# A change to a kernel

A Trainium2 kernel in raw Bass. Each change is traced through the code before it is run; then its result is given, and at the end why.

## The inputs

From the reference program:

~~~python
kernel_name = 'mk_perceiver_d1_seqx_r4_73dd31'
~~~

The reference program's inputs, by name, type and shape:

~~~text
x: float32 [1, 128, 512]
ctx_2048: float32 [1, 12544, 512]
mask_BxS2_ff1: float32 [1, 12544]
L0_xattn_Wq: float32 [512, 512]
L0_xattn_bq: float32 [512]
L0_xattn_Wk: float32 [512, 512]
L0_xattn_bk: float32 [512]
L0_xattn_Wv: float32 [512, 512]
L0_xattn_bv: float32 [512]
L0_xattn_Wqf: float32 [64, 32]
L0_xattn_Wkf: float32 [64, 32]
L0_xattn_Wo: float32 [512, 512]
L0_xattn_bo: float32 [512]
L0_attn_w_qkv: float32 [1536, 512]
L0_attn_w_swiglu: float32 [4096, 512]
L0_attn_w_out: float32 [512, 2048]
L0_ffn_w_router: float32 [2, 512]
L0_ffn_w_fc: float32 [2, 2048, 512]
L0_ffn_w_proj: float32 [2, 512, 2048]
~~~

## The kernel

This version passes the check below. Parts that the changes do not touch are left out, as marked.

~~~python
import concourse.bass as bass
from concourse import mybir
from contextlib import ExitStack
P = 128
D = 512
KC = D // P
NH = 16
HD = D // NH
FD = 64
NF = NH * FD
S_CTX = 12544
HALF = 256
# ... lines 13 to 17 left out
NT = S_CTX // P
GRP = P // HD
GF = GRP * FD
NPAIR = NF // P
PAIR = 2 * HD
# ... lines 23 to 26 left out
DEN_EPS = 1e-8
CUM_EPS = 1e-6
GK, GQ, GV = 0, 1, 2
GG, GU, GD = (3, 5, 7, 10), (4, 6, 9, 11), (8, 12, 13, 14)
GF_, GP = (15, 16, 17, 19, 21, 23, 25, 27), (18, 20, 22, 24, 26, 28, 29, 30)
# ... lines 32 to 34 left out
RAWS, HIS = 11, 8
EARLY = SLOTS_EARLY * KC * D
PIECE = 1024
# ... lines 38 to 46 stand in the diff
    return (g + 3) % RAWS
def perceiver_kernel(nc, x_in, ctx_in, mask_in, wq_in, bq_in, wk_in, bk_in, wv_in, bv_in, bdq_in, bdk_in,
                     bo_in, wo_in, wr_in, stream_in, ident_in, tri_in, out):
    f32, f32r = mybir.dt.float32, mybir.dt.float32r
    ALU, ACT, AX = mybir.AluOpType, mybir.ActivationFunctionType, mybir.AxisListType
    ctx = ExitStack()
    with ctx:
        def sb(name, shape, dt=f32, where=ctx):
            return where.enter_context(nc.sbuf_tensor(name, shape, dt))
        def sem(name):
            return ctx.enter_context(nc.semaphore(name))
# ... lines 58 to 61 left out
        x_sb = sb("x_sb", [P, D])
        ident = sb("ident", [P, P])
        mask = sb("mask", [P, NT])
        bias_cols = sb("bias_cols", [P, 2 * KC])
        qf_T = sb("qf_T", [P, NPAIR, P])
        ksum_acc = sb("ksum_acc", [P, NF])
        hid_T2 = [ksum_acc[:, i * D:(i + 1) * D].rearrange("p (k t) -> p k t", k=KC) for i in range(2)]
        stat = sb("stat", [P, 32])
        moments = sb("moments", [P, 2, 6])
        half = sb("half", [P, 1])
        rms_eps = sb("rms_eps", [P, 1])
        ones = sb("ones", [P, PAIR])
        den = sb("den", [P, NH])
        rden = sb("rden", [P, NH])
# ... lines 76 to 80 left out
        ctx_raw = sb("ctx_raw", [P, KC, HALF], f32, phase)
# ... lines 82 to 90 left out
        v_2 = sb("v_2", [P, 2, NPAIR, 2, PAIR], f32r, phase)
        phase.close()
        scope = ExitStack()
        kv_parts = sb("kv_parts", [P, NPAIR, 2, P], f32, scope)
# ... lines 95 to 97 left out
        kv_k = sb("kv_k", [P, NPAIR, PAIR])
        ksum_k = sb("ksum_k", [P, NPAIR, PAIR])
        bv = sb("bv", [P, D])
        bo = sb("bo", [P, D])
        tri = sb("tri", [P, P])
        att = sb("att", [P, D])
        wr_2 = sb("wr_2", [P, KC, 4], f32r)
        spare = sb("spare", [P, 368])
        act_hi = sb("act_hi", [P, KC, P], f32r)
        act_lo = sb("act_lo", [P, KC, P], f32r)
        x1 = sb("x1", [P, D])
        eq = sb("eq", [P, D])
        w_hi = [sb("w_hi0", [P, KC, D], f32r)]
        gate = sb("gate", [P, 2, D])
# ... lines 112 to 122 left out
        raw_slot(8)
        w_hi += [sb("w_hi3", [P, KC, D], f32r), sb("w_hi4", [P, KC, D], f32r)]
        raw_slot(9)
# ... lines 126 to 131 stand in the diff
            if r < SLOTS_EARLY:
                return early[:, r * KC * D:(r + 1) * KC * D].rearrange("p (k n) -> p k n", k=KC)
            return raw_x[r - SLOTS_EARLY][:, :, :]
        def low(g):
            return w_lo[slot_of(g)]
        def high(g):
            return w_lo[g] if g in BEFORE else w_hi[SPLIT.index(g) % HIS]
        wexp = kv_parts[:, 0:2, :, :].rearrange("p j x f -> p (j x f)")
        wval = kv_parts[:, 2:4, :, :].rearrange("p j x f -> p (j x f)")
        rcum = kv_parts[:, 4:6, :, :].rearrange("p j x f -> p (j x f)")
# ... lines 142 to 152 left out
        def bank(name):
            return ctx.enter_context(nc.psum_tensor(name, [P, 512], f32))
        k_bank = bank("k_bank")
        v_bank = bank("v_bank")
        f_ps = [bank("f_ps0"), bank("f_ps1")]
        kv_ps = ctx.enter_context(nc.psum_tensor("kv_ps", [P, NPAIR, 2, P], f32))
        kv_bank = [kv_ps[:, 2 * b:2 * b + 2, :, :].rearrange("p a b c -> p (a b c)") for b in range(4)]
        k_first = [k_bank, v_bank, kv_bank[2], kv_bank[3]]
        k_ps, v_ps = [k_bank[:, :], v_bank[:, :]], [kv_bank[1], kv_bank[2]]
        turn_ps = [kv_bank[3], f_ps[1]]
        o_ps = [v_bank[:, 0:D // 2], kv_bank[1][:, 0:D // 2]]
# ... lines 164 to 170 stand in the diff
        wk_loaded = [sem(f"wk_loaded{i}") for i in range(3)]
        ctxa_loaded = [sem("ctxa_loaded0"), sem("ctxa_loaded1")]
        bdk_loaded = sem("bdk_loaded")
# ... lines 174 to 183 left out
        consts_set = sem("consts_set")
# ... lines 185 to 219 left out
        ksum_added = sem("ksum_added")
        kv_done = sem("kv_done")
        ksumT_done = sem("ksumT_done")
        kv_left = [sem("kv_left0"), sem("kv_left1")]
        den_left = sem("den_left")
        bv_den_ready = sem("bv_den_ready")
        kvT_done = sem("kvT_done")
        kv_k_ready = [sem("kv_k_ready0"), sem("kv_k_ready1")]
        kv_zero = sem("kv_zero")
        ksum_ready = sem("ksum_ready")
        den_done = sem("den_done")
        num_done = sem("num_done")
        act_ready = sem("act_ready")
        actT_done = sem("actT_done")
        actT_ready = sem("actT_ready")
        o_done = sem("o_done")
        squares_ready = sem("squares_ready")
        gateq_ready = sem("gateq_ready")
# ... lines 238 to 243 stand in the diff
        hidT_ready = sem("hidT_ready")
        hidT_lo_ready = sem("hidT_lo_ready")
        act_hi_ready = sem("act_hi_ready")
# ... lines 247 to 257 left out
        x1_ready = sem("x1_ready")
# ... lines 259 to 263 left out
        wk_parts = [slice(0, 1), slice(1, 2), slice(2, 4)]
        ctx0_parts = [(ctx_raw, slice(0, 2), 0), (ctx_raw, slice(2, 4), 0), (ctx_raw_b, slice(0, 2), HALF),
                      (ctx_raw_b, slice(2, 4), HALF)]
# ... lines 267 to 272 left out
        def low_half(eng, g, h):
            eng.wait_ge(w_hi_ready, 2 * SPLIT.index(g) + h + 1)
            ks = slice(2 * h, 2 * h + 2)
            return eng.tensor_tensor(low(g)[:, ks, :], raw(g)[:, ks, :], high(g)[:, ks, :].bitcast(f32),
                                     ALU.subtract)
        block = ctx.enter_context(nc.Block())
        @block.sync
        def _(sp):
# ... lines 281 to 288 left out
            sp.dma_start(x_sb[:, :], x_in).then_inc(x_loaded, 16)
            sp.dma_start(ctx_raw_b, ctx_in[1, :, :, :]).then_inc(ctxb_loaded, 16)
            sp.dma_start(ident[:, :], ident_in).then_inc(ident_loaded, 16)
# ... lines 292 to 310 left out
            sp.dma_start(bv[:, :], bv_in).then_inc(tail_small_loaded, 16)
            sp.dma_start(bo[:, :], bo_in).then_inc(tail_small_loaded, 16)
# ... lines 313 to 317 left out
            sp.wait_ge(v_done, NT)
            sp.dma_start(w_o[:, :, :], wo_in).then_inc(wo_loaded, 16)
            sp.wait_ge(f_done, JOBS * NT)
            load_group(4)
            load_group(5)
            sp.wait_ge(kv_done, NT + 1)
# ... lines 324 to 329 left out
            for b in range(2):
                cols = slice(b * D // 2, (b + 1) * D // 2)
                sp.wait_ge(out_ready, b + 1)
                sp.dma_start(out[0, :, cols], hid[:, 0, cols]).then_inc(out_stored, 16)
            sp.wait_ge(out_stored, 32)
        @block.gpsimd
        def _(pool):
# ... lines 337 to 342 stand in the diff
                                   half[:, 0:1].to_broadcast([P, m]), ALU.pow).then_inc(rstd_ready, 1)
            def split_ctx_low(g, s, t, raw=ctx_raw):
                pool.wait_ge(ctx_hi_ready, g - TILES + 1)
                cols = slice(t * P, (t + 1) * P)
                pool.tensor_tensor(ctx_lo[:, s, :, cols], raw[:, :, t % 2 * P:(t % 2 + 1) * P],
                                   ctx_hi[:, s, :, cols].bitcast(f32), ALU.subtract).then_inc(ctx_lo_ready, 1)
            def add_features(n, t, first=False):
                pool.wait_ge(kf_ready, n + 1)
                pool.wait_ge(consts_set, 3) if first else pool.wait_ge(ksum_added, n)
                pool.tensor_tensor(ksum_acc[:, :].rearrange("p (j f) -> p j f", f=P),
                                   ksum_acc[:, :].rearrange("p (j f) -> p j f", f=P), kf[:, t % 2, :, :], ALU.add)\
                    .then_inc(ksum_added, 1)
# ... lines 355 to 360 left out
            pool.wait_ge(consts_set, 3)
            rstd(1, 8, 1)
            pool.wait_ge(wv_hi_ready, 1)
            pool.tensor_tensor(wv_lo[:, KC // 2:KC, :], wv_raw[:, KC // 2:KC, :],
                               wv_hi[:, KC // 2:KC, :].bitcast(f32), ALU.subtract).then_inc(wv_lo_ready, 1)
# ... lines 366 to 376 left out
            pool.wait_ge(k_done, KC * (LAST + 1))
            pool.memset(kv_k[:, :, :], 0.0).then_inc(kv_zero, 1)
# ... lines 379 to 388 stand in the diff
                pool.tensor_tensor(stat[:, 10 + i:11 + i], stat[:, 10 + i:11 + i], rms_eps[:, :], ALU.add)\
                    .then_inc(square_eps, 1)
# ... lines 391 to 398 stand in the diff
            rstd(3, 8, 1)
        @block.scalar
        def _(act):
            act.wait_ge(consts_set, 1)
            act.activation(stat[:, 31:32], half[:, :], ACT.Copy)
# ... lines 404 to 411 left out
            def split_tile_high(s, t, raw=ctx_raw):
                act.activation(ctx_hi[:, s, :, t * P:(t + 1) * P], raw[:, :, t % 2 * P:(t % 2 + 1) * P], ACT.Copy)\
                   .then_inc(ctx_hi_ready, 1)
            def keys_high(c, s, m, src, n):
                act.wait_ge(k_done, KC * c + m + 1)
                for h in range(2):
                    rows = slice(PAIR * h, PAIR * (h + 1))
                    act.activation(keys_2[rows, s, 2 * m + h, 0:n], src[rows, 0:n], ACT.Identity,
                                   bias=bias_cols[rows, KC + m:KC + m + 1]).then_inc(k_hi_ready, 1)
            def values_high(n, t, first, bank=v_bank):
                act.wait_ge(v_done, n + 1)
                if not first:
                    act.wait_ge(kv_done, n - 1)
                act.activation(v_2[:, t % 2, :, 0, :], bank[:, :].rearrange("p (j e) -> p j e", e=PAIR),
                               ACT.Copy).then_inc(v_hi_ready, 1)
            def features_share(n, i, first):
# ... lines 428 to 431 left out
                act.activation(fb[:, i % 2, :, :], f_ps[i % 2][:, :].rearrange("p (j x f) -> p j x f", j=2, x=2)
                               [:, :, 1, :], ACT.Copy).then_inc(fb_ready, 1)
            def features_high(n, t):
                act.wait_ge(kf_ready, n + 1)
                act.activation(kf_2[:, t % 2, :, 0, :], kf[:, t % 2, :, :], ACT.Copy).then_inc(kf_hi_ready, 1)
            def features_high_half(t, b):
                act.wait_ge(kf_ready, NT - 1 if t == 0 else NT + b)
                js = slice(b * NPAIR // 2, (b + 1) * NPAIR // 2)
                act.activation(kf_2[:, t, js, 0, :], kf[:, t, js, :], ACT.Copy).then_inc(kf_hi_ready, 1)
# ... lines 441 to 469 left out
            def qkv_high(i):
                g, k = BEFORE[i // KC], i % KC
                act.activation(high(g)[:, k, :], raw(g)[:, k, :], ACT.Copy).then_inc(qkv_hi_ready, 1)
# ... lines 473 to 479 left out
            def split_wk_high(i):
                act.wait_ge(wk_loaded[i], 16)
                act.activation(wk_hi[:, wk_parts[i], :, :], wk_raw[:, wk_parts[i], :, :], ACT.Copy).then_inc(wk_hi_ready, 1)
            def split_ctx0_high(i):
                raw, ks, at = ctx0_parts[i]
                act.activation(ctx_hi[:, 0, ks, at:at + HALF], raw[:, ks, :], ACT.Copy).then_inc(ctx0_hi_ready, 1)
# ... lines 486 to 495 left out
            act.activation(bd[:, 0, :], bdk, ACT.Copy).then_inc(bd_hi_ready, 1)
            act.wait_ge(bias_loaded, 32)
            for m in range(KC):
                keys_high(0, 0, m, k_first[m], CHUNK)
                if m == 0:
                    act.wait_ge(wv_loaded, 16)
                    act.activation(wv_hi[:, :, :], wv_raw, ACT.Copy).then_inc(wv_hi_ready, 1)
# ... lines 503 to 520 left out
            def weight_high(g):
                wait_loaded(act, g)
                if SPLIT.index(g) >= HIS:
                    act.wait_ge(group_used, SPLIT[SPLIT.index(g) - HIS] + 1)
                for h in range(2):
                    weight_half(g, h)
            def weight_half(g, h):
                ks = slice(2 * h, 2 * h + 2)
                act.activation(high(g)[:, ks, :], raw(g)[:, ks, :], ACT.Copy).then_inc(w_hi_ready, 1)
            tile_before_last(NT - 2, 0)
            act.wait_ge(v_done, TILES * LAST)
            weight_half(GG[0], 0)
            tile_last(NT - 1, 1)
            weight_half(GG[0], 1)
            act.wait_ge(ksumT_done, 1)
            act.wait_ge(kv_zero, 2)
            for h in range(2):
                rows, cols = slice(FD * h, FD * (h + 1)), slice(HD * h, HD * (h + 1))
# ... lines 539 to 551 stand in the diff
            weight_high(GG[1])
            act.wait_ge(kv_done, NT + 1)
            weight_high(GU[1])
            def turned_high(n):
                for b in range(2):
                    act.wait_ge(actT_done, 2 * n - 1 + b)
                    act.activation(act_hi[:, 2 * b:2 * b + 2, :], turn_ps[b][:, 0:2 * P].rearrange("p (k t) -> p k t", k=2),
                                   ACT.Copy).then_inc(act_hi_ready, 1)
            turned_high(2)
            act.wait_ge(tail_small_loaded, 16 * 4)
            act.activation(wr_2[:, :, 0:2], w_router[:, :, :], ACT.Copy).then_inc(wr_hi_ready, 1)
            act.wait_ge(group_used, GK + 1)
            act.activation(eq[:, :], k_ps[1], ACT.Square, scale=D ** -0.5, accum_out=stat[:, 10:11])\
               .then_inc(squares_ready, 1)
# ... lines 566 to 571 stand in the diff
               .then_inc(squares_ready, 1)
            act.activation(stat[:, 30:31], half[:, :], ACT.Sigmoid)
            act.wait_ge(squares_ready, 2)
            act.wait_ge(rms_ready, 2)
            act.activation(eq[:, :], k_ps[0], ACT.Sigmoid, scale=stat[:, 11:12]).then_inc(gateq_ready, 1)
            weight_high(GG[2])
            turned_high(3)
            weight_high(GD[0])
            def hidden_turned(n):
                act.wait_ge(hidT_done, n + 1)
                t = hid_hi[n % 2][:, :, :] if n in DOWNS else hid_T2[n % 2]
                act.activation(t, f_ps[n % 2][:, :].rearrange("p (k t) -> p k t", k=KC), ACT.Copy)\
                   .then_inc(hidT_ready, 1)
            nd = DFF // D
            for n in range(nd):
# ... lines 587 to 594 stand in the diff
                if n:
                    hidden_turned(n - 1)
                for g in ((), (GU[3], GD[1]), GF_[0:1], ())[n]:
                    weight_high(g)
            hidden_turned(nd - 1)
            for g in GF_[2:4]:
                weight_high(g)
            turned_high(4)
            def expert_high(n):
                act.wait_ge(group_used, GF_[n] + 1)
                if n >= 2:
                    act.wait_ge(hid_ready, nd + n - 1)
                act.activation(gate[:, n % 2, :], k_ps[n % 2], ACT.Copy, scale=0.5)\
                   .then_inc(fc_half_ready, 1)
            act.wait_ge(logit_neg_ready, 1)
            act.activation(logit[:, 3:5], logit[:, 0:2], ACT.Exp, bias=logit[:, 2:3]).then_inc(expl_ready, 1)
            for n in range(2 * nd):
# ... lines 612 to 618 stand in the diff
        def _(pe):
            def three(out_ps, st_hi, st_lo, mv_hi, mv_lo, start, stop, **kw):
                pe.matmul(out_ps, st_lo, mv_hi, start=start, stop=False, **kw)
                pe.matmul(out_ps, st_hi, mv_lo, start=False, stop=False, **kw)
                return pe.matmul(out_ps, st_hi, mv_hi, start=False, stop=stop, **kw)
            def keys_0(m, b, first=False):
                cols = slice(b * HALF, (b + 1) * HALF)
                for k in range(KC):
                    if first and k % 2 == 0:
                        pe.wait_ge(ctx0_lo_ready, 2 * b + k // 2 + 1)
                    last = three(k_first[m][:, cols], wk_hi[:, m, k, :], wk_lo[:, m, k, :], ctx_hi[:, 0, k, cols],
                                 ctx_lo[:, 0, k, cols], k == 0, k == KC - 1)
# ... lines 631 to 642 left out
            def value_step(n, s, t, k, bank=v_bank):
# ... lines 644 to 685 left out
            def key_values(n, t, first=False):
# ... lines 687 to 690 left out
                last.then_inc(kv_done, 1)
            def key_value(j, t, start, stop):
                return pe.matmul(kv_ps[:, j, :, :].rearrange("p x f -> p (x f)"),
                                 v_2[:, t % 2, j, :, :].rearrange("p x e -> p (x e)"),
                                 kf_2[:, t % 2, j, :, :].rearrange("p x f -> p (x f)"),
                                 start=start, stop=stop, skip_group_check=True)
            def feature_sums(part, b):
                for j in range(b * NPAIR // 2, (b + 1) * NPAIR // 2):
                    last = pe.matmul(v_bank[:, j * PAIR:(j + 1) * PAIR],
                                     kf[:, 1, j, :] if part else ksum_acc[:, j * P:(j + 1) * P], ones[:, :],
                                     start=part == 0 and j == 0, stop=part == 1, skip_group_check=True)
                return last
# ... lines 703 to 722 left out
            def period_last(c, s):
                n = TILES * c
                for t in range(LAST_TILES):
# ... lines 726 to 740 stand in the diff
                last.then_inc(ksumT_done, 1)
                pe.wait_ge(v_lo_ready, NT)
                for b in range(2):
                    pe.wait_ge(kf_lo_ready, NT + 1 + b)
                    for j in range(b * NPAIR // 2, (b + 1) * NPAIR // 2):
                        last = key_value(j, 1, False, True)
                    last.then_inc(kv_done, 1)
            def keep_warm(n, by=None, of=None):
                for _ in range(n):
                    pe.matmul(k_bank[:, :], ident[:, :] if by is None else by, x_sb[:, :] if of is None else of,
                              start=True, stop=True)
            def transposes(ps, src):
                for k in range(KC):
                    last = pe.transpose(ps[:, k * P:(k + 1) * P], src[:, k * P:(k + 1) * P], ident[:, :])
# ... lines 755 to 767 left out
            def wait_high(g):
                if g in BEFORE:
                    pe.wait_ge(qkv_hi_ready, KC * BEFORE.index(g) + KC)
                else:
                    pe.wait_ge(w_hi_ready, 2 * SPLIT.index(g) + 2)
            def hi_hi(g, ps, x, cols, start, turned=0):
# ... lines 774 to 783 left out
            def lo_hi(g, ps, x, cols, stop, turned=0):
                for k in range(KC):
                    if turned and k % 2 == 0:
                        pe.wait_ge(actT_ready, 2 * turned - 1 + k // 2)
                    last = pe.matmul(ps, x[:, k, :], high(g)[:, k, cols], start=False, stop=stop and k == KC - 1)
                return last
            full = slice(0, D)
            def group(g, ps, turned=0):
                hi_hi(g, ps, act_hi, full, True, turned)
                hi_lo(g, ps, act_hi, full)
                lo_hi(g, ps, act_lo, full, True, turned).then_inc(group_used, 1)
            pe.wait_ge(consts_set, 3)
            keep_warm(3, ksum_acc[:, 0:P], ksum_acc[:, 0:D])
# ... lines 797 to 800 left out
            for m in range(KC):
                keys_0(m, 1, m == 0)
                if m == 0:
                    pe.wait_ge(ident_loaded, 16)
                    pe.wait_ge(z0_ready, 2)
                    transposes(f_ps[0], z0).then_inc(z0T_done, 1)
            pe.wait_ge(z0T_ready, 1)
            pe.wait_ge(wq_loaded, 32)
            for m in range(KC):
                for k in range(KC):
                    last = pe.matmul(f_ps[1][:, m * P:(m + 1) * P], wq[:, k, m * P:(m + 1) * P],
# ... lines 812 to 818 left out
            period(LAST - 3, 1)
            period(LAST - 2, 0)
            period(LAST - 1, 1, HALF)
# ... lines 822 to 848 stand in the diff
                    for k in (0, 1):
# ... lines 850 to 858 stand in the diff
            turn(2, att, turn_ps)
            group(GK, k_ps[1], 2)
            def key_sum(b):
                pe.wait_ge(expk_ready, b + 1)
                pe.matmul(key_sum_ps[b], tri[:, :], wexp[:, halves[b]], start=True, stop=True).then_inc(cum_done, 1)
# ... lines 864 to 872 left out
            for b in range(2):
                cols = slice(b * D // 2, (b + 1) * D // 2)
                hi_hi(GV, val_ps[b], act_hi, cols, True)
# ... lines 876 to 888 stand in the diff
                if n >= 2:
                    pe.wait_ge(hidT_ready, n - 1)
                if n - 2 in DOWNS:
                    pe.wait_ge(hidT_lo_ready, DOWNS.index(n - 2) + 1)
                transposes(f_ps[n % 2], hid[:, n % 2, :]).then_inc(hidT_done, 1)
# ... lines 894 to 938 left out
            for n in range(2 * nd + 2):
                if n == 0:
# ... lines 941 to 948 left out
                    lo_hi(GF_[0], k_ps[0], act_lo, full, True).then_inc(group_used, 1)
# ... lines 950 to 961 left out
        def _(dve):
            links = [0]
            def link(ins):
                links[0] += 1
                ins.then_inc(chain, 1)
                dve.wait_ge(chain, links[0])
            def moments_of(src):
                link(dve.bn_stats(stat[:, 0:6], src))
                link(dve.bn_aggr(stat[:, 6:8], stat[:, 0:6]))
                dve.tensor_scalar(stat[:, 8:9], stat[:, 7:8], LN_EPS, None, ALU.add).then_inc(var_ready, 1)
            def normed(n, dst, src, ready):
                dve.wait_ge(rstd_ready, n)
                for cols in halves:
                    dve.tensor_scalar(dst[:, cols], src[:, cols], stat[:, 6:7], stat[:, 8:9],
                                      ALU.subtract, ALU.mult).then_inc(ready, 1)
# ... lines 977 to 985 left out
            def values_low(n, t, bank=v_bank):
                dve.wait_ge(v_hi_ready, n + 1)
                dve.tensor_tensor(v_2[:, t % 2, :, 1, :], bank[:, :].rearrange("p (j e) -> p j e", e=PAIR),
                                  v_2[:, t % 2, :, 0, :].bitcast(f32), ALU.subtract).then_inc(v_lo_ready, 1)
            def features_sum(n, t, i, first):
                if i == 0 and not first:
                    dve.wait_ge(ksum_added, n - 1)
                    dve.wait_ge(kf_lo_ready, n - 1)
                dve.wait_ge(fb_ready, JOBS * n + i + 1)
                dve.tensor_tensor(kf[:, t % 2, 2 * i:2 * i + 2, :],
                                  f_ps[i % 2][:, :].rearrange("p (j x f) -> p j x f", j=2, x=2)[:, :, 0, :],
                                  fb[:, i % 2, :, :], ALU.add).then_inc(fsum_ready, 1)
# ... lines 998 to 1002 left out
            def features_low(n, t):
                dve.wait_ge(kf_hi_ready, n + 1)
                dve.tensor_tensor(kf_2[:, t % 2, :, 1, :], kf[:, t % 2, :, :], kf_2[:, t % 2, :, 0, :].bitcast(f32),
                                  ALU.subtract)\
                   .then_inc(kf_lo_ready, 1)
            def features_low_half(t, b):
                js = slice(b * NPAIR // 2, (b + 1) * NPAIR // 2)
                dve.wait_ge(kf_hi_ready, NT - 1 + 2 * t + b)
                dve.tensor_tensor(kf_2[:, t, js, 1, :], kf[:, t, js, :], kf_2[:, t, js, 0, :].bitcast(f32),
                                  ALU.subtract).then_inc(kf_lo_ready, 1)
            def masked_features_last(b):
                js = slice(b * NPAIR // 2, (b + 1) * NPAIR // 2)
                dve.wait_ge(fsum_ready, JOBS * (NT - 1) + 2 * b + 2)
                dve.tensor_scalar(kf[:, 1, js, :], kf[:, 1, js, :], 0.0, mask[:, NT - 1:NT], ALU.max, ALU.mult)\
                   .then_inc(kf_ready, 1)
            def tile(n, t, first=False, keys=()):
                features_sum(n, t, 0, first)
                if not (first and t == 0):
                    features_low(n - 1, t - 1)
                features_sum(n, t, 1, False)
# ... lines 1023 to 1025 left out
                for i in range(2, JOBS):
                    features_sum(n, t, i, False)
# ... lines 1028 to 1030 left out
            def low_pieces(a, b):
                for g, h in PIECES[a:b]:
                    low_half(dve, g, h).then_inc(w_lo_ready, 1)
            def tile_before_last(n, t):
                features_sum(n, t, 0, False)
                features_low(n - 1, 1)
                for i in (1, 2):
                    features_sum(n, t, i, False)
                values_low(n, t)
                features_sum(n, t, 3, False)
# ... lines 1041 to 1052 stand in the diff
                features_low_half(1, 1)
            def qkv_low(i):
                g, k = BEFORE[i // KC], i % KC
                dve.wait_ge(qkv_hi_ready, i + 1)
                dve.tensor_tensor(low(g)[:, k, :], raw(g)[:, k, :], high(g)[:, k, :].bitcast(f32), ALU.subtract)\
# ... lines 1058 to 1065 left out
            def queries_out():
                for b in range(2):
                    dve.wait_ge(qf_done, b + 1)
                    dve.tensor_scalar(qf_T[:, 4 * b:4 * b + 4, :], kv_bank[b].rearrange("p (k t) -> p k t", k=4),
                                      0.0, None, ALU.max).then_inc(qf_ready, 1)
            def wk_low(i):
                dve.wait_ge(wk_hi_ready, i + 1)
                dve.tensor_tensor(wk_lo[:, wk_parts[i], :, :], wk_raw[:, wk_parts[i], :, :],
                                  wk_hi[:, wk_parts[i], :, :].bitcast(f32), ALU.subtract).then_inc(wk_lo_ready, 1)
            def ctx0_low(i):
                raw, ks, at = ctx0_parts[i]
                dve.wait_ge(ctx0_hi_ready, i + 1)
                dve.tensor_tensor(ctx_lo[:, 0, ks, at:at + HALF], raw[:, ks, :],
                                  ctx_hi[:, 0, ks, at:at + HALF].bitcast(f32), ALU.subtract).then_inc(ctx0_lo_ready, 1)
# ... lines 1080 to 1085 left out
            moments_of(x_sb[:, :])
            ctx0_low(2)
            ctx0_low(3)
            normed(1, z0, x_sb[:, :], z0_ready)
            dve.wait_ge(bd_hi_ready, 1)
            dve.tensor_tensor(bd[:, 1, :], bdk, bd[:, 0, :].bitcast(f32), ALU.subtract)\
# ... lines 1092 to 1095 left out
            dve.tensor_copy(z0_T, f_ps[0][:, :].rearrange("p (k t) -> p k t", k=KC)).then_inc(z0T_ready, 1)
            dve.wait_ge(wv_hi_ready, 1)
            dve.tensor_tensor(wv_lo[:, 0:KC // 2, :], wv_raw[:, 0:KC // 2, :],
                              wv_hi[:, 0:KC // 2, :].bitcast(f32), ALU.subtract).then_inc(wv_lo_ready, 1)
# ... lines 1100 to 1102 left out
            for m in range(KC):
                last = dve.tensor_scalar(q_T[:, m, :], f_ps[1][:, m * P:(m + 1) * P], bias_cols[:, m:m + 1],
                                         None, ALU.add)
# ... lines 1106 to 1115 left out
            period(LAST - 3, 1, pieces=3)
            qkv_low(3 * KC - 1)
            period(LAST - 2, 0)
# ... lines 1119 to 1130 stand in the diff
                parts = f_ps[b][:, :].rearrange("p (j x e) -> p j e x", j=4, x=2)
                for h in range(2):
# ... lines 1133 to 1152 stand in the diff
                    if n == 1:
                        dve.wait_ge(actT_done, b + 1)
                        dve.tensor_copy(act_T[:, ks, :], src).then_inc(actT_ready, 1)
                    else:
                        dve.wait_ge(act_hi_ready, 2 * (n - 2) + b + 1)
# ... lines 1158 to 1187 stand in the diff
                dve.scalar_tensor_tensor(out=wval[:, cols], in0=val_ps[b], scalar=stat[:, 9:10], in1=wexp[:, cols],
                                         op0=ALU.mult, op1=ALU.mult).then_inc(wval_ready, 1)
            def gated(b):
                link(dve.tensor_tensor(rcum[:, halves[b]], rcum[:, halves[b]], eq[:, halves[b]], ALU.mult))
# ... lines 1192 to 1200 stand in the diff
                gated(b)
                attended(b)
            low_pieces(6, 7)
            turned(3)
            nd = DFF // D
            def hidden_low(n):
                dve.wait_ge(hidT_ready, n + 1)
                dve.tensor_tensor(hid_lo[n % 2][:, :, :], f_ps[n % 2][:, :].rearrange("p (k t) -> p k t", k=KC),
# ... lines 1209 to 1215 stand in the diff
                e = gate[:, n % 2, :]
                link(dve.tensor_tensor(e, k_ps[n % 2], e, ALU.mult))
                if before_up[n]:
                    low_pieces(*before_up[n])
                dve.wait_ge(group_used, GU[n] + 1)
                dve.tensor_tensor(hid[:, n % 2, :], v_ps[n % 2], e, ALU.mult).then_inc(hid_ready, 1)
                if n:
                    hidden_low(n - 1)
            low_pieces(21, 26)
            def half_wait(g):
                def wait(b):
                    if b == 0:
                        dve.wait_ge(half_done, 1 if g == GD[-1] else 2)
# ... lines 1229 to 1234 stand in the diff
            low_pieces(26, 27)
            dve.wait_ge(logit_done, 1)
            dve.wait_ge(rstd_ready, 3)
            dve.tensor_tensor(stat[:, 13:14], stat[:, 8:9], stat[:, 8:9], ALU.mult)
            link(dve.tensor_scalar(logit[:, 0:2], v_ps[0][:, 0:2], stat[:, 8:9], None, ALU.mult))
            link(dve.scalar_tensor_tensor(out=logit[:, 0:2], in0=v_ps[0][:, 2:4], scalar=stat[:, 8:9], in1=logit[:, 0:2],
                                          op0=ALU.mult, op1=ALU.add))
            link(dve.tensor_reduce(logit[:, 2:3], logit[:, 0:2], AX.X, ALU.max))
            dve.tensor_scalar(logit[:, 2:3], logit[:, 2:3], -1.0, None, ALU.mult).then_inc(logit_neg_ready, 1)
            dve.wait_ge(expl_ready, 1)
            link(dve.tensor_reduce(logit[:, 5:6], logit[:, 3:5], AX.X, ALU.add))
            link(dve.reciprocal(logit[:, 5:6], logit[:, 5:6]))
            link(dve.tensor_scalar(logit[:, 3:5], logit[:, 3:5], logit[:, 5:6], stat[:, 13:14], ALU.mult, ALU.mult))
            link(dve.tensor_tensor(logit[:, 6:7], logit[:, 3:4], logit[:, 4:5], ALU.is_ge))
            link(dve.tensor_scalar(logit[:, 7:8], logit[:, 6:7], -1.0, 1.0, ALU.mult, ALU.add))
            link(dve.tensor_tensor(logit[:, 6:8], logit[:, 6:8], logit[:, 3:5], ALU.mult))
            for n in range(2 * nd):
                e = n // nd
                dve.wait_ge(fc_half_ready, n + 1)
                h = gate[:, n % 2, :]
                link(dve.tensor_tensor(h, k_ps[n % 2], h, ALU.max))
                dve.scalar_tensor_tensor(out=hid[:, n % 2, :], in0=h, scalar=logit[:, 6 + e:7 + e], in1=h,
# ... lines 1257 to 1263 stand in the diff
                dve.tensor_tensor(hid[:, 0, cols], x1[:, cols], half_ps[b], ALU.add).then_inc(out_ready, 1)
def kernel(**inputs):
    import numpy as np
# ... lines 1267 to 1272 left out
    def blocks(w, heads):
        b = np.zeros((HD * heads, FD * heads), w.dtype)
        for h in range(heads):
            b[HD * h:HD * (h + 1), FD * h:FD * (h + 1)] = w.T
# ... lines 1277 to 1283 left out
    for gs, ws in (((GQ, GK, GV), [by_in(w) for w in (wq, wk, wv)]),
                   (GG, [by_in(w) for w in np.split(w_g, len(GG))]), (GU, [by_in(w) for w in np.split(w_u, len(GU))]),
                   (GD, [w_out[:, n * KC:(n + 1) * KC] for n in range(len(GD))]), (GF_, fc), (GP, proj)):
        for g, w in zip(gs, ws):
            stream[g] = w.reshape(P, 2, PIECE).transpose(1, 0, 2)
    arrays = {
        "x": a["x"][0],
        "ctx": a["ctx_2048"][0].reshape(NH_CTX, HALF, KC, P).transpose(0, 3, 2, 1),
        "mask": a["mask_BxS2_ff1"][0].reshape(NT, P).T,
# ... lines 1293 to 1315 left out
~~~

## The check

Each version is built for the chip and then run in the instruction-level simulator with its race detector on. The run must end, and the outputs must be finite and agree with the reference within bounds. A version can fail by a data race, a semaphore race, a deadlock, NaN or inf, wrong values, a read of memory that it has not written, or a refusal by the build. The simulator fills memory that was never written with NaN and refuses most reads of bytes that still belong to an earlier tile.

## Change 1, to the kernel above

~~~diff
--- before.py
+++ after.py
@@ -38,9 +38,9 @@
 NPIECE = NG_EARLY * KC * D // PIECE
 STAGE = EARLY - 8 * PIECE
 BEFORE = [GK, GQ, GV]
-SPLIT = [GG[0], GU[0], GG[1], GU[1], GG[2], GD[0], GU[2], GG[3], GU[3], GD[1], GD[2], *GF_[0:6], GP[3],
-         GF_[6], GP[4], GF_[7], *GP[5:8]]
-FIRST = 3
+SPLIT = [GG[0], GU[0], GG[1], GU[1], GG[2], GD[0], GU[2], GG[3], GU[3], GD[1], GD[2], *GF_[0:5], GP[2],
+         GF_[5], GP[3], GF_[6], GP[4], GF_[7], *GP[5:8]]
+FIRST = 2
 PIECES = [(g, h) for g in SPLIT for h in range(2)]
 DOWNS = [0, 1, 2, *range(DFF // D + FIRST, 3 * DFF // D)]
 def slot_of(g):
@@ -126,6 +126,10 @@
         w_hi += [sb(f"w_hi{i}", [P, KC, D], f32r) for i in (5, 6, 7)]
         raw_slot(10)
         halves = [slice(0, D // 2), slice(D // 2, D)]
+        def by_head(a):
+            return a.rearrange("p (h e) -> p h e", e=HD)
+        def per_head(a, b):
+            return a[:, b * NH // 2:(b + 1) * NH // 2].unsqueeze(2).to_broadcast([P, NH // 2, HD])
         act_T = hid[:, 1, :].rearrange("p (k t) -> p k t", k=KC)
         def raw(g):
             r = slot_of(g)
@@ -164,7 +168,7 @@
         val_ps = [kv_bank[1][:, 0:D // 2], kv_bank[2][:, 0:D // 2]]
         sum_ps = [f_ps[1][:, 0:D // 2], kv_bank[0][:, 0:D // 2]]
         key_sum_ps = [f_ps[0][:, 0:D // 2], v_bank[:, 0:D // 2]]
-        num_ps, den_ps = kv_bank[0], v_bank
+        num_ps, den_ps = kv_bank[0:2], [v_bank[:, :], kv_bank[2]]
         half_ps = [kv_bank[0][:, 0:D // 2], kv_bank[3][:, 0:D // 2]]
         x_loaded = sem("x_loaded")
         ident_loaded = sem("ident_loaded")
@@ -238,6 +242,7 @@
         expk_ready = sem("expk_ready")
         wval_ready = sem("wval_ready")
         cum_done = sem("cum_done")
+        rcum_ready = sem("rcum_ready")
         gateg_ready = sem("gateg_ready")
         hid_ready = sem("hid_ready")
         hidT_done = sem("hidT_done")
@@ -337,6 +342,7 @@
             pool.memset(half[:, :], -0.5).then_inc(consts_set, 1)
             pool.memset(ones[:, :], 1.0).then_inc(consts_set, 1)
             pool.memset(ksum_acc[:, :], 0.0).then_inc(consts_set, 1)
+            pool.memset(spare[:, 0:1], CUM_EPS).then_inc(consts_set, 1)
             def rstd(n, col, m):
                 pool.wait_ge(var_ready, n)
                 pool.tensor_tensor(stat[:, col:col + m], stat[:, col:col + m],
@@ -379,10 +385,10 @@
             pool.memset(ksum_k[:, :, :], 0.0).then_inc(kv_zero, 1)
             add_features(NT - 2, 0)
             pool.wait_ge(tail_small_loaded, 16 * 4)
-            pool.wait_ge(den_left, 1)
-            pool.tensor_tensor(att[:, :].rearrange("p (h e) -> p h e", h=NH),
-                               bv[:, :].rearrange("p (h e) -> p h e", h=NH),
-                               den[:, :].unsqueeze(2).to_broadcast([P, NH, HD]), ALU.mult).then_inc(bv_den_ready, 1)
+            for b, cols in enumerate(halves):
+                pool.wait_ge(den_left, b + 1)
+                pool.tensor_tensor(by_head(att[:, cols]), by_head(bv[:, cols]), per_head(den, b), ALU.mult)\
+                    .then_inc(bv_den_ready, 1)
             rstd(2, 8, 2)
             for i in range(2):
                 pool.wait_ge(squares_ready, i + 1)
@@ -391,8 +397,8 @@
                 pool.wait_ge(square_eps, i + 1)
                 pool.tensor_tensor(stat[:, 10 + i:11 + i], stat[:, 10 + i:11 + i], half[:, 0:1], ALU.pow)\
                     .then_inc(rms_ready, 1)
-            z1 = gate[:, 0, :]
-            pool.wait_ge(act_ready, 4)
+            z1 = bo[:, :]
+            pool.wait_ge(act_ready, 6)
             pool.tensor_scalar(z1, x1[:, :], stat[:, 6:7], stat[:, 8:9], ALU.subtract, ALU.mult).then_inc(z1_ready, 1)
             pool.wait_ge(z1_ready, 1)
             pool.tensor_tensor(x1[:, :], x1[:, :], z1, ALU.add).then_inc(x1_ready, 1)
@@ -539,13 +545,15 @@
                 last = act.activation(ksum_k[rows, :, cols],
                                       v_bank[rows, :].rearrange("p (j e) -> p j e", e=PAIR)[:, :, cols], ACT.Copy)
             last.then_inc(ksum_ready, 1)
-            act.wait_ge(kv_done, NT)
+            act.wait_ge(kv_done, NT + 1)
+            for b in (2, 3):
+                act.activation(kv_parts[:, 2 * b:2 * b + 2, :, :], kv_ps[:, 2 * b:2 * b + 2, :, :], ACT.Copy)\
+                   .then_inc(kv_left[1], 1)
             for b in range(2):
-                act.activation(kv_parts[:, 2 * b:2 * b + 2, :, :], kv_ps[:, 2 * b:2 * b + 2, :, :], ACT.Copy)\
-                   .then_inc(kv_left[0], 1)
-            act.wait_ge(den_done, 1)
-            act.activation(den[:, :], den_ps[:, :].rearrange("p (h e) -> p h e", h=NH)[:, :, 0], ACT.Copy)\
-               .then_inc(den_left, 1)
+                act.wait_ge(den_done, b + 1)
+                act.activation(den[:, b * NH // 2:(b + 1) * NH // 2],
+                               den_ps[b][:, 0:D // 2].rearrange("p (h e) -> p h e", e=HD)[:, :, 0], ACT.Copy)\
+                   .then_inc(den_left, 1)
             act.wait_ge(v_done, NT)
             act.wait_ge(f_done, JOBS * NT)
             weight_high(GU[0])
@@ -566,6 +574,10 @@
             act.wait_ge(rms_ready, 1)
             for cols in halves:
                 act.activation(wexp[:, cols], k_ps[1][:, cols], ACT.Exp, scale=stat[:, 10:11]).then_inc(expk_ready, 1)
+            act.wait_ge(consts_set, 4)
+            for b, cols in enumerate(halves):
+                act.wait_ge(cum_done, 1 + b)
+                act.activation(rcum[:, cols], key_sum_ps[b], ACT.Identity, bias=spare[:, 0:1]).then_inc(rcum_ready, 1)
             act.wait_ge(group_used, GQ + 1)
             act.wait_ge(squares_ready, 1)
             act.activation(eq[:, :], k_ps[0], ACT.Square, scale=D ** -0.5, accum_out=stat[:, 11:12])\
@@ -587,8 +599,6 @@
                 act.wait_ge(group_used, GG[n] + 1)
                 if n >= 2:
                     act.wait_ge(hid_ready, n - 1)
-                if n == 0:
-                    act.wait_ge(x1_ready, 1)
                 act.activation(gate[:, n % 2, :], k_ps[n % 2], ACT.Sigmoid).then_inc(gateg_ready, 1)
                 for g in ((GU[2], GG[3]), (), GD[2:3], GF_[1:2])[n]:
                     weight_high(g)
@@ -612,7 +622,7 @@
                 expert_high(n)
                 if n:
                     hidden_turned(nd + n - 1)
-                for g in (GF_[4:5], GF_[5:6], GP[3:4], (GF_[6], GP[4]), GF_[7:8], GP[5:7], GP[7:8], ())[n]:
+                for g in (GF_[4:5], GP[2:3], GF_[5:6], (GP[3], GF_[6]), (GP[4], GF_[7]), GP[5:7], GP[7:8], ())[n]:
                     weight_high(g)
             hidden_turned(3 * nd - 1)
         @block.tensor
@@ -726,15 +736,15 @@
                     values_last(n + t, s, t, [(c, s, n + t, t, i) for i in range(JOBS)])
                     if t == 0:
                         key_values(n - 1, 1)
+                pe.wait_ge(ksum_added, NT - 1)
+                for b in range(2):
+                    feature_sums(0, b)
                 pe.wait_ge(v_lo_ready, NT - 1)
                 for b in range(2):
                     pe.wait_ge(kf_lo_ready, NT - 1 + b)
                     for j in range(b * NPAIR // 2, (b + 1) * NPAIR // 2):
                         last = key_value(j, 0, False, False)
                 last.then_inc(kv_done, 1)
-                pe.wait_ge(ksum_added, NT - 1)
-                for b in range(2):
-                    feature_sums(0, b)
                 for b in range(2):
                     pe.wait_ge(kf_ready, NT + b)
                     last = feature_sums(1, b)
@@ -822,27 +832,33 @@
             period_last(LAST, 0)
             def denominators(js):
                 for j in js:
-                    last = pe.matmul(den_ps[:, j * PAIR:(j + 1) * PAIR], qf_T[:, j, :], ksum_k[:, j, :], start=True,
-                                     stop=True)
+                    last = pe.matmul(den_ps[j // 4][:, j % 4 * PAIR:(j % 4 + 1) * PAIR], qf_T[:, j, :], ksum_k[:, j, :],
+                                     start=True, stop=True)
                 return last
+            def turned_pairs(b, js, xs):
+                for j in js:
+                    for x in range(xs):
+                        last = pe.matmul(f_ps[b][:, (j % 4) * P:(j % 4 + 1) * P], kv_parts[:, j, x, :], ident[:, :],
+                                         is_transpose=True, start=x == 0, stop=x == xs - 1, skip_group_check=True)
+                return last
+            def numerators(b):
+                pe.wait_ge(kv_k_ready[b], 1)
+                for j in range(4 * b, 4 * b + 4):
+                    last = pe.matmul(num_ps[b][:, j % 4 * PAIR:(j % 4 + 1) * PAIR], qf_T[:, j, :], kv_k[:, j, :],
+                                     start=True, stop=True)
+                last.then_inc(num_done, 1)
             pe.wait_ge(ksum_ready, 1)
             denominators(range(3))
+            pe.wait_ge(kv_left[0], 1)
+            turned_pairs(0, range(4), 1).then_inc(kvT_done, 1)
             for part in range(2):
-                for b in range(2):
-                    pe.wait_ge(kv_left[b], part + 1)
-                    for j in (4 * b + 2 * part, 4 * b + 2 * part + 1):
-                        for x in range(2):
-                            last = pe.matmul(f_ps[b][:, (j % 4) * P:(j % 4 + 1) * P], kv_parts[:, j, x, :], ident[:, :],
-                                             is_transpose=True, start=x == 0, stop=x == 1, skip_group_check=True)
-                    if part == 1:
-                        last.then_inc(kvT_done, 1)
-            denominators(range(3, NPAIR)).then_inc(den_done, 1)
-            for j in range(NPAIR):
-                if j % 4 == 0:
-                    pe.wait_ge(kv_k_ready[j // 4], 1)
-                last = pe.matmul(num_ps[:, j * PAIR:(j + 1) * PAIR], qf_T[:, j, :], kv_k[:, j, :],
-                                 start=True, stop=True)
-            last.then_inc(num_done, 1)
+                pe.wait_ge(kv_left[1], part + 1)
+                last = turned_pairs(1, (4 + 2 * part, 5 + 2 * part), 2)
+            last.then_inc(kvT_done, 1)
+            denominators(range(3, 4)).then_inc(den_done, 1)
+            numerators(0)
+            denominators(range(4, NPAIR)).then_inc(den_done, 1)
+            numerators(1)
             def turn(n, src, ps):
                 for b in range(2):
                     pe.wait_ge(act_ready, 2 * n - 1 + b)
@@ -850,9 +866,9 @@
                         last = pe.transpose(ps[b][:, k * P:(k + 1) * P], src[:, (2 * b + k) * P:(2 * b + k + 1) * P],
                                             ident[:, :])
                     last.then_inc(actT_done, 1)
-            keep_warm(1)
             turn(1, att, turn_ps)
             pe.wait_ge(wo_loaded, 16)
+            pe.wait_ge(den_left, 2)
             for b in range(2):
                 out_half(b)
             keep_warm(1)
@@ -876,13 +892,14 @@
                 hi_lo(GV, val_ps[b], act_hi, cols)
                 last = lo_hi(GV, val_ps[b], act_lo, cols, True)
                 last.then_inc(value_done if b == 0 else group_used, 1)
+            def filler():
+                pe.matmul(kv_bank[3][:, 0:D // 2], ident[:, :], x_sb[:, 0:D // 2], start=True, stop=True)
+            filler()
             for b in range(2):
                 pe.wait_ge(wval_ready, b + 1)
                 pe.matmul(sum_ps[b], tri[:, :], wval[:, b * D // 2:(b + 1) * D // 2], start=True, stop=True)\
                     .then_inc(cum_done, 1)
-                if b == 0:
-                    for _ in range(3):
-                        pe.matmul(kv_bank[3][:, 0:D // 2], ident[:, :], x_sb[:, 0:D // 2], start=True, stop=True)
+            filler()
             turn(3, att, turn_ps)
             def hidden_turn(n):
                 pe.wait_ge(hid_ready, n + 1)
@@ -1041,12 +1058,12 @@
                 masked_features(n, t)
             def tile_last(n, t):
                 features_sum(n, t, 0, False)
+                features_sum(n, t, 1, False)
+                masked_features_last(0)
                 features_low_half(0, 0)
-                features_sum(n, t, 1, False)
+                features_sum(n, t, 2, False)
                 features_low_half(0, 1)
-                masked_features_last(0)
-                for i in (2, 3):
-                    features_sum(n, t, i, False)
+                features_sum(n, t, 3, False)
                 masked_features_last(1)
                 features_low_half(1, 0)
                 values_low(n, t, k_bank)
@@ -1119,12 +1136,9 @@
             period(LAST - 1, 1, keys=HALF)
             tile_before_last(NT - 2, 0)
             tile_last(NT - 1, 1)
-            low_pieces(0, 1)
-            dve.wait_ge(kv_done, NT + 1)
-            for b in (2, 3):
-                dve.tensor_copy(kv_parts[:, 2 * b:2 * b + 2, :, :], kv_ps[:, 2 * b:2 * b + 2, :, :])\
-                   .then_inc(kv_left[1], 1)
-            low_pieces(1, 2)
+            dve.wait_ge(kv_done, NT)
+            dve.tensor_reduce(kv_parts[:, 0:4, 0, :], kv_ps[:, 0:4, :, :].rearrange("p j x f -> p j f x"), AX.X, ALU.add)\
+               .then_inc(kv_left[0], 1)
             dve.wait_ge(kv_zero, 2)
             for b in range(2):
                 dve.wait_ge(kvT_done, b + 1)
@@ -1133,20 +1147,18 @@
                     rows, cols = slice(FD * h, FD * (h + 1)), slice(HD * h, HD * (h + 1))
                     last = dve.tensor_reduce(kv_k[rows, 4 * b:4 * b + 4, cols], parts[rows, :, cols, :], AX.X, ALU.add)
                 last.then_inc(kv_k_ready[b], 1)
-            dve.wait_ge(den_left, 1)
-            link(dve.tensor_scalar(rden[:, :], den[:, :], DEN_EPS, None, ALU.add))
-            link(dve.reciprocal(rden[:, :], rden[:, :]))
-            def by_head(a):
-                return a.rearrange("p (h e) -> p h e", h=NH)
-            def per_head(a):
-                return a.unsqueeze(2).to_broadcast([P, NH, HD])
-            dve.wait_ge(bv_den_ready, 1)
-            dve.wait_ge(num_done, 1)
-            link(dve.tensor_tensor(att[:, :], num_ps, att[:, :], ALU.add))
-            for b in range(2):
-                a = by_head(att[:, :])[:, b * NH // 2:(b + 1) * NH // 2, :]
-                dve.tensor_tensor(a, a, per_head(rden[:, :])[:, b * NH // 2:(b + 1) * NH // 2, :], ALU.mult)\
+            for b, cols in enumerate(halves):
+                hs = slice(b * NH // 2, (b + 1) * NH // 2)
+                dve.wait_ge(den_left, b + 1)
+                link(dve.tensor_scalar(rden[:, hs], den[:, hs], DEN_EPS, None, ALU.add))
+                link(dve.reciprocal(rden[:, hs], rden[:, hs]))
+                dve.wait_ge(bv_den_ready, b + 1)
+                dve.wait_ge(num_done, b + 1)
+                link(dve.tensor_tensor(att[:, cols], num_ps[b][:, 0:D // 2], att[:, cols], ALU.add))
+                dve.tensor_tensor(by_head(att[:, cols]), by_head(att[:, cols]), per_head(rden, b), ALU.mult)\
                    .then_inc(act_ready, 1)
+                if b == 0:
+                    link(dve.tensor_tensor(x1[:, :], x_sb[:, :], bo[:, :], ALU.add))
             def turned(n):
                 for b in range(2):
                     ks, src = slice(2 * b, 2 * b + 2), turn_ps[b][:, 0:2 * P].rearrange("p (k t) -> p k t", k=2)
@@ -1158,30 +1170,30 @@
                         dve.tensor_tensor(act_lo[:, ks, :], src, act_hi[:, ks, :].bitcast(f32), ALU.subtract)\
                            .then_inc(actT_ready, 1)
             turned(1)
-            link(dve.tensor_tensor(x1[:, :], x_sb[:, :], bo[:, :], ALU.add))
             def centered(ps, wait):
                 for b, cols in enumerate(halves):
                     wait(b)
-                    link(dve.tensor_tensor(x1[:, cols], x1[:, cols], ps[b], ALU.add))
-                    link(dve.bn_stats(moments[:, b, :], x1[:, cols]))
+                    link(dve.scalar_tensor_tensor(out=x1[:, cols], in0=ps[b], scalar=1.0, in1=x1[:, cols],
+                                                  op0=ALU.mult, op1=ALU.add, accum_out=stat[:, 14 + b:15 + b]))
+                    if b == 0:
+                        dve.bn_stats(moments[:, b, :], x1[:, cols])
+                link(dve.tensor_scalar(stat[:, 16:17], stat[:, 14:15], stat[:, 15:16], 1.0 / D, ALU.add, ALU.mult))
+                for cols in halves:
+                    dve.tensor_scalar(att[:, cols], x1[:, cols], stat[:, 16:17], None, ALU.subtract).then_inc(act_ready, 1)
+                link(dve.bn_stats(moments[:, 1, :], x1[:, halves[1]]))
                 link(dve.bn_aggr(stat[:, 6:8], moments[:, :, :].rearrange("p b s -> p (b s)")))
-                for cols in halves:
-                    dve.tensor_scalar(att[:, cols], x1[:, cols], stat[:, 6:7], None, ALU.subtract).then_inc(act_ready, 1)
-            low_pieces(2, 3)
+            low_pieces(0, 2)
             centered(o_ps, lambda b: dve.wait_ge(o_done, b + 1))
             dve.tensor_scalar(stat[:, 8:9], stat[:, 7:8], LN_EPS, None, ALU.add)
             link(dve.tensor_scalar(stat[:, 9:10], stat[:, 7:8], 1.0 + RMS_EPS, RMS_EPS * LN_EPS, ALU.mult, ALU.add))
             dve.tensor_scalar(rms_eps[:, :], stat[:, 9:10], RMS_EPS, None, ALU.mult).then_inc(var_ready, 1)
             turned(2)
-            low_pieces(3, 5)
+            low_pieces(2, 5)
             dve.wait_ge(wr_hi_ready, 1)
             dve.tensor_tensor(wr_2[:, :, 2:4], w_router[:, :, :], wr_2[:, :, 0:2].bitcast(f32), ALU.subtract)\
                .then_inc(wr_ready, 1)
             dve.wait_ge(rms_ready, 1)
             low_pieces(5, 6)
-            for b, cols in enumerate(halves):
-                dve.wait_ge(cum_done, 1 + b)
-                link(dve.tensor_scalar(rcum[:, cols], key_sum_ps[b], CUM_EPS, None, ALU.add))
             def value_product(b, sem_, count):
                 cols = halves[b]
                 dve.wait_ge(sem_, count)
@@ -1192,9 +1204,10 @@
             def attended(b):
                 dve.wait_ge(cum_done, 3 + b)
                 dve.tensor_tensor(att[:, halves[b]], sum_ps[b], rcum[:, halves[b]], ALU.mult).then_inc(act_ready, 1)
-            link(dve.reciprocal(rcum[:, halves[0]], rcum[:, halves[0]]))
+            for b, cols in enumerate(halves):
+                dve.wait_ge(rcum_ready, b + 1)
+                link(dve.reciprocal(rcum[:, cols], rcum[:, cols]))
             value_product(0, value_done, 1)
-            link(dve.reciprocal(rcum[:, halves[1]], rcum[:, halves[1]]))
             value_product(1, group_used, GV + 1)
             dve.wait_ge(gateq_ready, 1)
             for b in range(2):
@@ -1209,7 +1222,6 @@
                                   hid_hi[n % 2][:, :, :].bitcast(f32), ALU.subtract).then_inc(hidT_lo_ready, 1)
             before_gate = ((7, 10), (10, 13), (13, 16), (18, 20))
             before_up = ((), (), (16, 18), (20, 21))
-            dve.wait_ge(x1_ready, 1)
             for n in range(nd):
                 low_pieces(*before_gate[n])
                 dve.wait_ge(gateg_ready, n + 1)
@@ -1229,6 +1241,7 @@
                     else:
                         dve.wait_ge(group_used, g + 1)
                 return wait
+            dve.wait_ge(x1_ready, 1)
             centered(half_ps, half_wait(GD[-1]))
             dve.tensor_scalar(stat[:, 8:9], stat[:, 7:8], LN_EPS, None, ALU.add).then_inc(var_ready, 1)
             turned(4)
@@ -1257,7 +1270,7 @@
                                          op0=ALU.mult, op1=ALU.mult).then_inc(hid_ready, 1)
                 if n > FIRST:
                     hidden_low(nd + n - 1)
-                low_pieces(*((27, 28), (28, 30), (30, 32), (32, 36), (36, 40), (40, 42), (42, 46), (46, 48))[n])
+                low_pieces(*((27, 28), (28, 30), (30, 34), (34, 38), (38, 42), (42, 44), (44, 48), (48, 50))[n])
             hidden_low(3 * nd - 1)
             for b, cols in enumerate(halves):
                 half_wait(GP[-1])(b)
~~~

### Trace

1. Hunks in order.
 - `SPLIT` gains `GP[2]`, and `FIRST` becomes 2.
 - `by_head` and `per_head` move up. `num_ps` becomes banks kv 0 and 1, and `den_ps` becomes v_bank and kv 2.
 - A `rcum_ready` semaphore is new.
 - Pool: `memset(spare[:, 0:1], CUM_EPS)` is the fourth `consts_set`. bv*den is split in halves. z1 moves into `bo` and waits for `act_ready` 6.
 - ACT: copies kv banks 2 and 3, takes `den` in halves, writes `rcum` with bias `spare`, drops its `x1_ready` wait, and has a new weight order.
 - PE: `feature_sums(0, b)` moves earlier; the turn, denominator and numerator order changes; fillers move.
 - DVE: `tile_last` is reordered; it reduces kv banks 0 and 1, works on attention in halves, uses `accum_out` in `centered`, moves its `x1_ready` wait, and has new piece ranges.

2. SPLIT. The length is 11+5+1+1+1+1+1+1+3 = 25, so there are 50 pieces, and the DVE list ends at (48, 50). The ACT order GF4, GP2, GF5, GP3, GF6, GP4, GF7, GP5 to GP7 equals SPLIT from index 15. For slot reuse, index 16 (GP2) waits for SPLIT[8] = GU3, index 19 (GF6) for GF0, and index 24 (GP7) for GP2, which is group 22. Before DVE's n=5 product, GF5 (index 17) needs piece 36; (34, 38) is done at n=3. GF7 (index 21) needs 44, done at n=5. `hidden_low` starts at n=3 with nd+2, the first late member of DOWNS. The PE line that uses FIRST is left out; the printed counts agree.

3. Does the earlier `feature_sums(0, b)` overwrite v_bank while tile NT-2's values are being read? It now precedes `pe.wait_ge(v_lo_ready, NT - 1)`. It waits for `ksum_added` NT-1, given by `add_features(NT - 2, 0)`, which waits for `kf_ready` NT-1. That comes from `masked_features` in `tile_before_last`, behind `values_low(n, t)` on the strict-FIFO Vector queue, and `values_low` itself waits for ACT's `v_hi_ready`. Both readers are ordered before it.

4. KV banks. `kv_done` reaches NT-1 at the t=0 products, NT after pairs 0 to 3, and NT+1 after pairs 4 to 7. DVE waits for NT and reads pairs 0 to 3, banks 0 and 1, while PE writes banks 2 and 3. ACT waits for NT+1 and reads banks 2 and 3. The reduce input is partition plus j, f, x, and fills `kv_parts[:, 0:4, 0, :]`; `turned_pairs(0, range(4), 1)` reads only x=0. The sum over x happens before the transpose instead of during it. The Trainium skill (Advanced Engine Details and Errata) allows one instruction to read several PSUM banks.

5. Denominators. Pairs 4 to 7 write kv_bank[2] after `kv_left[1]` reached 2, so ACT's reads are over. `numerators(0)` writes kv_bank[0] after `kv_k_ready[0]`, which follows the DVE reduce. ACT reads v_bank for `den` half 0 after pair 3; no later denominator touches v_bank. `o_ps[0]` is v_bank, and `pe.wait_ge(den_left, 2)` guards it. `turn(1)` writes kv_bank[3] after `kv_left[1]` 2, and f_ps[1] after `numerators(1)` waited for `kv_k_ready[1]`.

6. `tile_last`. `masked_features_last(0)` waits for `fsum_ready` JOBS*(NT-1)+2, supplied by sums 0 and 1 just before it. The `kf_lo_ready` order stays (0,0), (0,1), (1,0), (1,1). ACT's tile_last body is left out; nothing printed closes a cycle.

7. x1, bo, z1. DVE reads `bo` after `bv_den_ready` 1, which Pool gives only past `tail_small_loaded` 64. Pool writes z1 into `bo` after `act_ready` 6, the end of `attended(1)`, long after that linked read and after stat 6:8. Then `x1_ready` precedes the second `centered`, which rewrites x1 and stat. ACT's dropped wait protected `gate[:, 0, :]`, no longer z1's home.

8. `centered`. stat 14 and 15 are linked before stat 16 reads them; the unlinked `bn_stats` for b=0 precedes later linked instructions. There is one PSUM input per instruction. att counts reach 3 and 4 for `turn(2)`, and 7 and 8 for `turn(4)`.

9. `rcum`. ACT waits for `cum_done` 1+b, then DVE for `rcum_ready` b+1. PE's key sums wait for `expk_ready`, which is earlier on ACT. No cycle. The first filler writes kv_bank[3] after the GK group waited for `actT_ready`, so the turned reads are over.

10. Who owns the bytes of `spare[:, 0:1]` between the memset and the bias read? `spare` is allocated after `phase.close()`, following kv_parts (8 KiB), kv_k, ksum_k, bv, bo (2 KiB each), tri, att and wr_2. Those reuse the addresses the phase released. So `spare` starts about 18.5 KiB, plus the left-out lines 95 to 97, past where the phase began. The phase holds ctx_raw (4 KiB), v_2 (2*8*2*64*4 = 8 KiB) and left-out declarations. Is it long enough to reach there? `kv_k` is zeroed only after `pool.wait_ge(k_done, KC * (LAST + 1))`, and `weight_half(GG[0], 0)`, which fills w_hi0 lying above `spare`, waits for `v_done` TILES*LAST. Both waits fit memory still in use by the phase, on both sides of `spare`. Until this change `spare` was only padding: tri 128 + wr_2 16 + 368 = 512 floats.

11. The memset is issued at the start, with no wait for the phase's end. Is it ordered with the phase buffer's writers? The only wait for `consts_set` 4 is ACT's, just before the late bias read. PE waits for 3; ACT begins with `act.wait_ge(consts_set, 1)`; SP's first loads show no such wait. ACT's `split_ctx0_high` and `split_wk_high`, and DVE's `ctx0_low` and `wk_low`, wait for loads and one another, not for the memset. If such a buffer covers `spare`, Pool and another writer touch the same bytes unordered. If a buffer first written later covers it, the order may exist through `rstd_ready`, but the constant is then overwritten by stream data, and `bias=spare[:, 0:1]` adds that data to every cumulative key sum. The exact buffer is in left-out lines 76 to 90.

12. Weighing. The bank moves, counts and the x1/bo hand-over close on printed lines. The weak place is the constant put into `spare` at the start, in memory that the phase still uses. The forecast is a data race between the early memset and the phase buffer's traffic. Wrong values come second, if those writers happen to be ordered behind Pool. A pass would need `spare` to lie outside the phase.

Verdict before the run: it fails with a data race (chance of passing: 22 in 100).

### Result

The version failed with a data race.

~~~text
RaceCondition: Single-core race (core 0)
WRITE(ctx_raw) without proper synchronization with prior op WRITE(spare) which is Pool instruction #8, but this WRITE is only synchronized with Pool instructions through #4. The current op is SDMA packets on HWDGE queue of SP (qSPDynamicHW) engines 0,1,2,3,4,5,6,7,8,9,10,11,12,13,14,15 (#2 on engine 0).
Prior Instruction I-188 :  PL Memset out=[dt.float32@spare_set:[[368, 128], [1, 1]]] mode=Const constant=897988541  update:S[consts_set]++1
Current Instruction I-54 :  SP DMACopy out=[dt.float32@ctx_raw_set+512:[[1024, 128], [1, 512]]] in=[dt.float32@in_ctx_set+512:[[1024, 128], [1, 512]]] queue=qSPDynamicHW mode=Copy oob_is_err=True cce_op=AluOpType.bypass single_packet=False ant_dge_precooked=True  update:S[ctxa_loaded1]+=16
~~~

## Trying a fix

Step 11 found this fault. Pool #8, the `spare` memset I-188, is unordered with SP's I-54, which loads the second half of `ctx_raw` and is synchronized only through Pool #4. The constant must be written after the last use of `ctx_raw`; the final `k_done` wait supplies that.

~~~diff
--- before.py
+++ after.py
@@ -343,5 +343,4 @@
             pool.memset(ones[:, :], 1.0).then_inc(consts_set, 1)
             pool.memset(ksum_acc[:, :], 0.0).then_inc(consts_set, 1)
-            pool.memset(spare[:, 0:1], CUM_EPS).then_inc(consts_set, 1)
             def rstd(n, col, m):
                 pool.wait_ge(var_ready, n)
@@ -384,4 +383,5 @@
             pool.memset(kv_k[:, :, :], 0.0).then_inc(kv_zero, 1)
             pool.memset(ksum_k[:, :, :], 0.0).then_inc(kv_zero, 1)
+            pool.memset(spare[:, 0:1], CUM_EPS).then_inc(consts_set, 1)
             add_features(NT - 2, 0)
             pool.wait_ge(tail_small_loaded, 16 * 4)
~~~

All key products come before the final `k_done` count, and they consume every split of `ctx_raw`, so its loads and reads should precede the moved memset. Early waits still count three increments, and ACT still waits for the fourth, on which nothing that Pool needs beforehand depends. No space is added. The remaining risk is a second fault hidden by the early stop, most likely in the reordered tail or in left-out lines that use `FIRST`. Chance of passing: 80 in 100.

The patched version passed the check.

The pass confirms that the moved memset is ordered after the traffic on `ctx_raw`; the patched version was not run on a chip. The patch cures the fault, giving up only the memset's early slot. "Must be written after" is too strong: memory outside the phase would also serve. "Early waits still count three" misses `act.wait_ge(consts_set, 1)`. That the key products consume every split was a guess at left-out lines.

## Why change 1 failed

A Pool write and a DMA write issued by SP to the same bytes need an order that semaphores give; the check's race detector enforces this. Before the change, no printed line accessed `spare`, and the kernel passed the check with the overlap.

A chip would meet this fault too (not run). If the copy lands second, `CUM_EPS` is gone and the bias adds context data. If the memset lands second, it overwrites one context value per partition, and later context loads likely erase the constant.

The trace in hindsight. Steps 10 and 11 decided it. One sentence of step 11 is false: it places the exact buffer in left-out lines, but the declaration of `ctx_raw` is printed between the left-out lines 76 to 80 and 82 to 90. The sums hold: 18.5 KiB before `spare` without left-out lines, 25 groups and 50 pieces. Step 10 rested on left-out lines for the buffer under `spare`, and calling `spare` only padding was a guess. Step 11's inspection of SP's loads also rested on lines partly left out. Its second fault, the constant overwritten before the bias read, did not show in the patched version, which writes the constant late. The pass of the patched version fits the closed steps on banks, counts and the `bo` hand-over under this check, not on a chip.

To carry over. When a change first uses a tensor allocated after a scope is closed, check which earlier buffers share its addresses, and whether its first write waits for their last use. A constant set at kernel start belongs in memory that nothing else uses until the constant's last read; otherwise write it behind a wait for the last earlier use of those bytes.
